# A change to a kernel

A Trainium2 kernel in raw Bass. Each change is traced through the code before it is run; then its result is given, and at the end why.

## The inputs

From the reference program:

~~~python
kernel_name = 'mk_vit_tower_postln_d2_tok_img1024_r4_194d34'
~~~

The reference program's inputs, by name, type and shape:

~~~text
x: float32 [8, 256, 64, 2]
L0_tok_log_dt: float32 [256]
L0_tok_inv_A_real: float32 [256, 64]
L0_tok_A_imag: float32 [256, 64]
L0_tok_B_ri: float32 [256, 64, 2]
L0_attn_Wqkv: float32 [256, 768]
L0_attn_Wout: float32 [256, 256]
L0_attn_head_scales: float32 [8]
L0_attn_head_dirs: float32 [8, 3]
L0_ffn_ln_g: float32 [256]
L0_ffn_ln_b: float32 [256]
L0_ffn_wq: float32 [256, 256]
L0_ffn_wk: float32 [256, 256]
L0_ffn_wv: float32 [256, 256]
L0_ffn_wo: float32 [256, 256]
L0_ffn_gate_w: float32 [8, 256]
L0_ffn_w1: float32 [8, 256, 1024]
L0_ffn_b1: float32 [8, 1024]
L0_ffn_w2: float32 [8, 1024, 256]
L0_ffn_b2: float32 [8, 256]
L1_attn_Wq: float32 [256, 128]
L1_attn_Wk: float32 [256, 128]
L1_attn_Wv: float32 [256, 256]
L1_attn_Wgk1: float32 [256, 16]
L1_attn_Wgk2: float32 [16, 128]
L1_attn_bgk2: float32 [128]
L1_attn_Wg: float32 [256, 256]
L1_attn_Wo: float32 [256, 256]
L1_attn_gw: float32 [64]
L1_ffn_W1: float32 [8, 256, 1024]
L1_ffn_b1: float32 [8, 1024]
L1_ffn_W2: float32 [8, 1024, 256]
L1_ffn_b2: float32 [8, 256]
L1_ffn_Wg: float32 [256, 8]
L1_ffn_bg: float32 [8]
~~~

## The kernel

This version passes the check below. Parts that the changes do not touch are left out, as marked.

~~~python
import numpy as np
from contextlib import ExitStack
import concourse.bass as bass
from concourse import mybir
fp32 = mybir.dt.float32
f32r = mybir.dt.float32r
bf16 = mybir.dt.bfloat16
i32 = mybir.dt.int32
u32 = mybir.dt.uint32
ALU = mybir.AluOpType
ACT = mybir.ActivationFunctionType
AX = mybir.AxisListType
P = 128
B, T, D = 8, 256, 256
N_STATE = 64
DC = D // P
LN_EPS = 1e-5
NEG = -1e30
class Counted:
    def __init__(self, eng, sem):
        self.eng, self.sem, self.n = eng, sem, 0
    def mark(self, ins):
        self.n += 1
        ins.then_inc(self.sem, 1)
        return ins
    def step(self, ins):
        self.mark(ins)
        self.eng.wait_ge(self.sem, self.n)
    def sync(self):
        if self.n:
            self.eng.wait_ge(self.sem, self.n)
class Weights:
    def __init__(self, nc, ctx, whole, io):
        def sb(name, shape):
            return ctx.enter_context(nc.sbuf_tensor(name, shape, fp32))
        def rows_view(ap):
            return ap.rearrange("(c p) n -> p c n", p=P)
        self.loaded = whole.enter_context(nc.semaphore("weights_loaded"))
# ... lines 39 to 70 left out
def s4_tokens(nc, ctx, whole, x, log_dt, inv_a_real, a_imag, b_ri, h0, ident, xs, weights):
    CH, HF, NB, NA = B, T // P, 64, 4
    HP, NG = P, 4
    GT = HP // NG
    M = CH * NA
    J = P // M
    TI = GT // J
    def sb(name, shape, dt=fp32):
        return ctx.enter_context(nc.sbuf_tensor(name, shape, dt))
    xin = sb("s4_x", [P, HF, CH, N_STATE, 2])
    bin_ = sb("s4_b", [P, HF, N_STATE, 2])
    ea = sb("s4_ea", [P, 2 + HF * N_STATE])
    ex = [sb(f"s4_ex{i}", [P, 2 + HF * N_STATE]) for i in range(3)]
    exi = sb("s4_exi", [P, 2 + HF * N_STATE], i32)
    aim = sb("s4_aim", [P, HF, N_STATE])
    q = [sb(f"s4_q{i}", [P, HF, N_STATE]) for i in range(5)]
    da = sb("s4_da", [P, 2, HF, N_STATE])
    cb = sb("s4_cb", [P, 2, CH, HF, N_STATE])
    ct = sb("s4_ct", [P, HF, CH, N_STATE])
    dat = sb("s4_dat", [P, 2, HP])
    cbt = sb("s4_cbt", [P, 2, CH, HP])
    pw = [sb(f"s4_pw{i}", [P, 2, GT, NB]) for i in range(2)]
    cs = [sb(f"s4_cs{i}", [P, 2, GT, CH, NA]) for i in range(2)]
    csn = [sb(f"s4_csn{i}", [P, GT, CH, NA]) for i in range(2)]
    dk = [sb(f"s4_dk{i}", [P, 2, HP]) for i in range(8)]
    dk2 = sb("s4_sq", [P, HP])
    t1, t2 = sb("s4_t1", [P, 2, GT, NB // 2]), sb("s4_t2", [P, 2, GT, NB // 2])
    pt1, pt2 = sb("s4_pt1", [P, 2, GT, 2 * CH]), sb("s4_pt2", [P, 2, GT, 2 * CH])
    out = [sb(f"s4_out{i}", [P, TI, NB]) for i in range(4)]
    ps = [ctx.enter_context(nc.psum_tensor(f"s4_ps{i}", [P, 512], fp32)) for i in range(8)]
# ... lines 101 to 113 stand in the diff
        dr, di = d[:, 0, :], d[:, 1, :]
        for _ in n:
            dr, di = dr.unsqueeze(len(dr.shape)), di.unsqueeze(len(di.shape))
        dr, di = dr.to_broadcast(shp), di.to_broadcast(shp)
        size = 1
        for k in n:
            size *= k
# ... lines 121 to 124 left out
        s.mark(v.tensor_tensor(u[0], src[0], dr, ALU.mult))
        s.mark(v.tensor_tensor(w[0], src[1], di, ALU.mult))
        s.mark(v.tensor_tensor(u[1], src[0], di, ALU.mult))
        s.step(v.tensor_tensor(w[1], src[1], dr, ALU.mult))
        s.mark(v.tensor_tensor(dst[0], u[0], w[0], ALU.subtract))
        s.step(v.tensor_tensor(dst[1], u[1], w[1], ALU.add))
    with nc.Block() as block:
        @block.sync
        def _(sp):
            sp.dma_start(ea[:, 0:HF], log_dt).then_inc(loaded, 16)
            sp.dma_start(ea[:, HF:].rearrange("p (f n) -> p f n", f=HF),
                         inv_a_real.rearrange("(f p) n -> p f n", p=P)).then_inc(loaded, 16)
            sp.dma_start(aim[:, :, :], a_imag.rearrange("(f p) n -> p f n", p=P)).then_inc(loaded, 16)
# ... lines 138 to 144 stand in the diff
                g, f = n // HF, n % HF
                sp.wait_ge(copied, n + 1)
                for j in range(J):
                    t0 = f * P + g * GT + j * TI
                    sp.dma_start(h0[t0:t0 + TI].rearrange("t c (a b) -> (c a) t b", b=NB),
                                 out[n % 4][j * M:(j + 1) * M, :, :]).then_inc(stored[n % 4], 16)
            for k in range(4):
                sp.wait_ge(stored[k], 16 * J * NG * HF // 4)
        @block.gpsimd
        def _(pool):
            nc.gpsimd.memset(ident[:, :], 0.0).then_inc(constants, 1)
# ... lines 156 to 168 stand in the diff
                cg, tok = cs[g % 2], slice(g * GT, (g + 1) * GT)
                if g >= 2:
                    pool.wait_ge(banks_full, g - 1)
                    pool.wait_ge(negated, g - 1)
                for i in range(2):
                    s.step(g_.tensor_copy(cg[:, i, :, :, 0], cbt[:, i, :, tok].rearrange("p c t -> p t c")))
                cmul(g_, s, (pt1, pt2), [cg[:, i, :, :, 1] for i in range(2)], [cg[:, i, :, :, 0] for i in range(2)],
                     dk[6][:, :, tok], [CH])
                cmul(g_, s, (pt1, pt2), [cg[:, i, :, :, 2:4] for i in range(2)],
                     [cg[:, i, :, :, 0:2] for i in range(2)], dk[7][:, :, tok], [CH, 2])
                pool.sem_inc(strides, 1)
            pool.wait_ge(zeroed, 16)
        @block.vector
        def _(dve):
            s = Counted(dve, steps)
            v = nc.vector
            dve.wait_ge(loaded, 16 * NLOAD)
# ... lines 186 to 197 left out
            for f in range(HF):
                s.mark(v.tensor_scalar(a[:, f, :], ea[:, HF + f * N_STATE:HF + (f + 1) * N_STATE],
                                       ea[:, f:f + 1], -0.5, ALU.mult, ALU.mult))
                s.mark(v.tensor_scalar(b[:, f, :], aim[:, f, :], ea[:, f:f + 1], 0.5, ALU.mult, ALU.mult))
            s.sync()
            s.mark(v.tensor_tensor(m[:, :, :], b[:, :, :], b[:, :, :], ALU.mult))
            s.step(v.tensor_scalar(dn[:, :, :], a[:, :, :], -1.0, 1.0, ALU.mult, ALU.add))
            s.mark(v.tensor_tensor(dn[:, :, :], dn[:, :, :], dn[:, :, :], ALU.mult))
            s.step(v.tensor_tensor(w[:, :, :], a[:, :, :], a[:, :, :], ALU.mult))
            s.mark(v.tensor_tensor(dn[:, :, :], dn[:, :, :], m[:, :, :], ALU.add))
            s.step(v.tensor_tensor(w[:, :, :], w[:, :, :], m[:, :, :], ALU.add))
            s.mark(v.reciprocal(dn[:, :, :], dn[:, :, :]))
# ... lines 210 to 228 stand in the diff
                cur, nxt = dk[k], dk[k + 1]
                s.mark(v.tensor_tensor(dk2[:, :], cur[:, 1, :], cur[:, 1, :], ALU.mult))
                s.step(v.tensor_tensor(nxt[:, 0, :], cur[:, 0, :], cur[:, 0, :], ALU.mult))
                s.mark(v.tensor_tensor(nxt[:, 0, :], nxt[:, 0, :], dk2[:, :], ALU.subtract))
                s.step(v.scalar_tensor_tensor(nxt[:, 1, :], cur[:, 0, :], 2.0, cur[:, 1, :], ALU.mult, ALU.mult))
            dve.sem_inc(squares, 1)
            for g in range(NG):
# ... lines 236 to 238 left out
                s.mark(v.memset(pg[:, 0, :, 0:1], 1.0))
# ... lines 240 to 244 left out
                dve.sem_inc(powers, 1)
        @block.scalar
        def _(act):
            for k in range(5):
                act.wait_ge(transposed, k + 1)
                for i in range(4 if k < 4 else 2):
                    n = 4 * k + i
                    dst = cbt[:, n // CH, n % CH, :] if n < 2 * CH else dat[:, n - 2 * CH, :]
                    last = nc.scalar.copy(dst, ps[k][:, i * P:(i + 1) * P])
# ... lines 254 to 260 left out
            for g in range(NG):
                if g + 1 < NG:
                    negate(g + 1)
                act.wait_ge(banks_full, g + 1)
                for f in range(HF):
                    n = HF * g + f
                    if n >= 4:
                        act.wait_ge(stored[n % 4], 16 * J * (n // 4))
                    nc.scalar.copy(out[n % 4][:, :, :], ps[n][:, :].rearrange("p (t b) -> p t b", b=NB))\
# ... lines 270 to 276 stand in the diff
                last = nc.tensor.transpose(ps[n // 4][:, (n % 4) * P:(n % 4 + 1) * P],
                                           src.rearrange("p f n -> p (f n)"), ident[:, :])
                if n % 4 == 3 or n == NT - 1:
                    last.then_inc(transposed, 1)
            pe.wait_ge(columns, 5)
            for g in range(NG):
                pe.wait_ge(powers, g + 1)
                pe.wait_ge(negated, g + 1)
                for i in range(TI):
                    for part in range(2):
                        for j in range(J):
                            t = j * TI + i
                            for f in range(HF):
                                rows = slice(64 * f, 64 * f + 64)
                                lhs = csn[g % 2][rows, t] if part else cs[g % 2][rows, 0, t]
                                last = nc.tensor.matmul(
                                    ps[HF * g + f][j * M:(j + 1) * M, i * NB:(i + 1) * NB],
# ... lines 294 to 329 left out
        return n // self.slots, n % self.slots
    def due(self, u, lag):
        end = u - lag
        return [end // self.quad] if 0 <= end < self.units and end % self.quad == self.quad - 1 else []
AV_LAG = 2
OUT_LAG = AV_LAG + 2
NORM_LAG = OUT_LAG + 1
PT_RING = 8
WARM = {"a0_stack": 50, "a1_stack": 50, "xf_t": 10, "h2_t": 40, "g_qk": 45, "p2_t": 40}
def main_loop(nc, ctx, whole, io, h0, x3, ident, weights):
    NTB = 4
    TOK = NTB * P
    PAIRS = B // 2
    F = 1024
    FT = F // P
    E_IT = 2
    NHG, DK, DV = 4, 32, 64
    att0 = Attention("a0", 8, 32, True)
    att1 = Attention("a1", 32, 8, False)
    def sb(name, shape, dt=fp32, c=ctx):
        return c.enter_context(nc.sbuf_tensor(name, shape, dt))
    def dram(name, shape):
        return nc.dram_tensor(name, shape, fp32).ap()
# ... lines 353 to 361 left out
    stats, mv = sb("stats", [P, NTB, 6]), sb("mv", [P, NTB, 2])
    rs = [sb(f"rs{i}", [P, 16]) for i in range(3)]
    w1, w2 = sb("w1", [P, E_IT, DC, F]), sb("w2", [P, E_IT, FT, D])
    b1r, b1c = sb("b1r", [E_IT * FT, P]), sb("b1c", [P, E_IT * FT])
# ... lines 366 to 371 left out
    acc = [sb(f"acc{i}", [P, T]) for i in range(2)]
# ... lines 373 to 382 left out
    hid = sb("hid", [P, E_IT, FT, T])
# ... lines 384 to 390 left out
    ps = [ctx.enter_context(nc.psum_tensor(f"ps{i}", [P, 512], fp32)) for i in range(8)]
    xs = {a.name: {k: dram(f"{a.name}_{k}_parts", (a.heads, 4, a.dim, TOK)) for k in "qk"} for a in (att0, att1)}
    sg = Signals(nc, ctx, "m")
    once = Signals(nc, whole, "w")
    done, go = once("done"), {k: once(f"go_{k}") for k in ("sp", "pe", "act", "pool")}
    constants, ready = once("constants"), once("ready")
# ... lines 397 to 407 left out
    def _(sp):
# ... lines 409 to 461 left out
        with sp.Fori(0, PAIRS) as j:
            for e in range(E_IT):
                sp.dma_start(w1[:, e, :, :], rows_view(io["L0_ffn_w1"][E_IT * j + e])).then_inc(sg("w_in"), 16)
                sp.dma_start(w2[:, e, :, :], rows_view(io["L0_ffn_w2"][E_IT * j + e])).then_inc(sg("w_in"), 16)
                sp.dma_start(b1r[e * FT:(e + 1) * FT, :],
# ... lines 467 to 474 left out
            for bb in range(2):
                sp.dma_start(x3[j + PAIRS * bb].rearrange("(k p) d -> p k d", p=P), hb[:, 2 * bb:2 * bb + 2, :])\
                    .then_inc(pair_io, 16)
            sp.sem_inc(done, 1)
            sp.wait_ge(go["sp"], 1)
            sp.sem_clear(go["sp"])
        sp.wait_ge(pair_io, pair_ready(PAIRS))
    @block.gpsimd
    def _(pool):
        g = nc.gpsimd
        g.memset(onesr[:, :], 1.0).then_inc(constants, 1)
        g.tensor_copy(identb[:, :], ident[:, :]).then_inc(constants, 1)
        g.memset(mask_s[:, :], 0.0).then_inc(constants, 1)
        g.memset(mask_t[:, :], 0.0).then_inc(constants, 1)
        g.memset(mask_g[:, :], 1.0).then_inc(constants, 1)
        pool.wait_ge(constants, 5)
        g.memset(mask_s[:, 2 * P:], NEG).then_inc(constants, 1)
        g.memset(mask_t[:, 0:P], NEG).then_inc(constants, 1)
        g.affine_select(out=mask_s[:, P:2 * P], in_=mask_s[:, P:2 * P], compare_op=ALU.is_ge, fill=NEG,
                        base=0, pattern=[[-1, P]], channel_multiplier=1).then_inc(constants, 1)
        g.affine_select(out=mask_t[:, P:2 * P], in_=mask_t[:, P:2 * P], compare_op=ALU.is_ge, fill=NEG,
                        base=0, pattern=[[1, P]], channel_multiplier=-1).then_inc(constants, 1)
        g.affine_select(out=mask_g[:, :], in_=mask_g[:, :], compare_op=ALU.is_ge, fill=0.0,
                        base=0, pattern=[[1, P]], channel_multiplier=-1).then_inc(constants, 1)
        for a in (att0, att1):
            g.memset(vpad[a.name][:, :, :, :, :], 0.0).then_inc(constants, 1)
        g.memset(sd[:, :, :], 0.0).then_inc(constants, 1)
        pool.wait_ge(constants, 13)
        for a in (att0, att1):
            for buf in range(2):
                for kt in range(2):
                    g.memset(vpad[a.name][:, buf, kt, :, a.dim:a.dim + 1], 1.0).then_inc(constants, 1)
        pool.wait_ge(constants, 21)
# ... lines 508 to 521 left out
        with pool.Fori(0, PAIRS) as j:
# ... lines 523 to 531 left out
            attention_feed(att1)
            pool.wait_ge(sg("h3"), 1)
            pool.sem_inc(done, 1)
            pool.wait_ge(go["pool"], 1)
            pool.sem_clear(go["pool"])
    @block.tensor
    def _(pe):
        mm = nc.tensor.matmul
        pe.wait_ge(ready, 1)
        pe.wait_ge(constants, 21)
        def keep_warm(n, bank=5):
            for _ in range(n):
                mm(ps[bank][:, 0:3 * P], identb[:, :], mask_s[:, :], start=True, stop=True)
        def transposes(src, name, after=None):
            if after:
                keep_warm(WARM.get(name, 0))
                pe.wait_ge(*after)
            for c in range(DC):
                for tb in range(NTB):
# ... lines 551 to 575 left out
        def attention(a):
# ... lines 577 to 620 left out
            def outputs_t(k):
# ... lines 622 to 624 left out
                for qb in range(2):
                    last = nc.tensor.transpose(ps[7][:, qb * P:(qb + 1) * P],
                                               acc[k % 2][:, qb * P:(qb + 1) * P], ident[:, :])
# ... lines 628 to 632 left out
                for qb in range(2):
                    last = nc.tensor.transpose(ps[6][0:a.group, qb * P:(qb + 1) * P],
                                               mx[:, g % 2, qb, 0:a.group], ident[:, :])
                last.then_inc(sg(n_ + "_mt_full"), 1)
            def after_scores(u):
                for k in a.due(u, OUT_LAG):
                    outputs_t(k)
                for k in a.due(u, AV_LAG):
                    values(k)
            pe.wait_ge(sg(n_ + "_v"), 2)
            if a.lanes > 1:
                pe.wait_ge(sg("ones_row"), 1)
            pe.wait_ge(sg(n_ + "_hi"), 4)
            pe.wait_ge(sg(n_ + "_lo"), 4)
            keep_warm(WARM[n_ + "_stack"])
            for p in range(a.groups + 2):
                gs, gt = p, p - 2
                if gs < a.groups:
# ... lines 651 to 666 left out
        def experts():
            pe.wait_ge(sg("w_in"), 16 * 4 * E_IT)
            nc.tensor.transpose(ps[6][:, 0:E_IT * FT], b1r[:, :], ident[0:E_IT * FT, 0:E_IT * FT])\
                .then_inc(sg("b1_full"), 1)
            pe.wait_ge(sg("xf_t_ev"), 2)
            n = 0
            for e in range(E_IT):
                mv_ = [tt[:, c, :].rearrange("p (b k t) -> p k b t", b=2, k=2)[:, e] for c in range(DC)]
                for f2 in range(FT // 2):
# ... lines 676 to 684 left out
            for e in range(E_IT):
                pe.wait_ge(sg("up_ev"), FT * (e + 1))
                for bb in range(2):
                    o = ps[(0, 1, 6, 7)[2 * e + bb]][:, 0:D]
                    for f in range(FT):
                        last = mm(o, hid[:, e, f, bb * P:(bb + 1) * P], w2[:, e, f, :], start=f == 0,
                                  stop=f == FT - 1)
                    last.then_inc(sg("down_full"), 1)
        def linear_attention():
# ... lines 694 to 709 left out
            keep_warm(WARM["g_qk"], bank=4)
            pe.wait_ge(sg("g_qk"), 2)
# ... lines 712 to 736 left out
        with pe.Fori(0, PAIRS) as j:
# ... lines 738 to 745 left out
            transposes(yb, "xf_t", (sg("xf"), 1))
            experts()
            transposes(ha, "h2_t", (sg("h2"), 1))
# ... lines 749 to 753 left out
    def _(act):
        sc = nc.scalar
        act.wait_ge(ready, 1)
        def transposed(name):
            act.wait_ge(sg(name + "_full"), 1)
            sc.copy(tt[:, 0, :], ps[0][:, :]).then_inc(sg(name + "_ev"), 1)
        def qkv(a):
            for n in range(4):
                act.wait_ge(sg(a.name + "_qk_full"), n + 1)
                sc.copy(hl[("q_hi", "k_hi")[n % 2]][:, n // 2, :], ps[2 + n][:, :]).then_inc(sg(a.name + "_hi"), 1)
            for n in range(2):
                act.wait_ge(sg(a.name + "_v_full"), n + 1)
                sc.copy(vb[:, 2 * n:2 * n + 2, :], ps[6 + n][:, :].rearrange("p (b d) -> p b d", b=2))\
                    .then_inc(sg(a.name + "_v"), 1)
        def attention(a):
            n_ = a.name
            def heads_out(k):
# ... lines 771 to 773 left out
                sc.copy(acc[k % 2][:, :], ps[4 + k % 2][:, 0:T]).then_inc(sg(n_ + "_acc"), 1)
            for u in range(a.units):
# ... lines 776 to 778 left out
                sc.activation(pt[u % PT_RING][:, :], ps[2 + u % 2][:, :], ACT.Exp).then_inc(sg(n_ + "_exp"), 1)
# ... lines 780 to 784 left out
        def experts():
            act.wait_ge(sg("b1_full"), 1)
            sc.copy(b1c[:, :], ps[6][:, 0:E_IT * FT]).then_inc(sg("b1_ev"), 1)
            act.wait_ge(sg("b1_ev"), 1)
            for n in range(E_IT * FT // 2):
                act.wait_ge(sg("up_full"), n + 1)
                for i in range(2):
                    f = 2 * n + i
                    sc.activation(hid[:, f // FT, f % FT, :], ps[2 + n % 4][:, i * T:(i + 1) * T], ACT.Gelu,
                                  bias=b1c[:, f:f + 1]).then_inc(sg("up_ev"), 1)
        def linear_attention():
            sc.preload_act_table_set("natural_log_exp_and_others")
            act.wait_ge(sg("g_u_full"), 1)
            sc.copy(u1[:, :], ps[4][0:16, :]).then_inc(sg("g_u"), 1)
            for tb in range(NTB):
                act.wait_ge(sg("g_vg_full"), tb + 1)
                o = ps[(6, 7, 0, 1)[tb]]
                sc.copy(vb[:, tb, :], o[:, 0:D]).then_inc(sg("g_vg"), 1)
                sc.copy(gb[:, tb, :], o[:, D:]).then_inc(sg("g_vg"), 1)
            act.wait_ge(sg("g_z"), 1)
            sc.activation(ge[:, :], ge[:, :], ACT.Exp).then_inc(sg("g_a"), 1)
            act.wait_ge(sg("g_a"), 1)
            sc.activation(ge[:, :], ge[:, :], ACT.Ln, bias=1.0).then_inc(sg("g_a"), 1)
            act.wait_ge(sg("g_d"), 1)
            sc.activation(ge[:, :], gz[:, :], ACT.Exp).then_inc(sg("g_a"), 1)
            sc.activation(gm[:, :], gz[:, :], ACT.Exp, scale=-1.0).then_inc(sg("g_a"), 1)
            act.wait_ge(sg("g_vg"), 8)
            sc.activation(yb[:, :, :], gb[:, :, :], ACT.Exp, scale=-1.0).then_inc(sg("g_a"), 1)
            sc.activation(dr[:, :], dr[:, :], ACT.Exp).then_inc(sg("g_dr"), 1)
            act.wait_ge(sg("g_kt_full"), 1)
            sc.copy(kT[:, :, :], ps[6][:, 0:2 * P].rearrange("p (b k) -> p b k", b=2)).then_inc(sg("g_kt"), 1)
            for tb in range(NTB):
                act.wait_ge(sg("g_o_full"), tb + 1)
                sc.activation(hb[:, tb, :], ps[(0, 1, 6, 7)[tb]][:, 0:D], ACT.Square).then_inc(sg("g_sq"), 1)
        with act.Fori(0, PAIRS) as j:
# ... lines 820 to 827 left out
            transposed("xf_t")
            experts()
            transposed("h2_t")
            linear_attention()
            transposed("p2_t")
# ... lines 833 to 835 left out
    def _(dve):
        v = nc.vector
        s = Counted(dve, once("prepare"))
        dve.wait_ge(wt.loaded, 16 * len(wt.loads))
        dve.wait_ge(constants, 1)
        wq = wt.wqkv0[:, :, 0:D].rearrange("p c (h k) -> p c h k", h=8)
        for c in range(DC):
# ... lines 843 to 845 left out
            s.step(v.tensor_tensor(gp[:, c], wt.dirs[:, :, :],
                                   gq[:, c, :].unsqueeze(2).to_broadcast([P, 8, 3]), ALU.mult))
# ... lines 848 to 856 left out
        def qkv(a):
            for n in range(4):
                dve.wait_ge(sg(a.name + "_hi"), n + 1)
                w = ("q", "k")[n % 2]
                v.tensor_tensor(hl[w + "_lo"][:, n // 2, :], ps[2 + n][:, :], hl[w + "_hi"][:, n // 2, :]
                                .bitcast(fp32), ALU.subtract).then_inc(sg(a.name + "_lo"), 1)
        def attention(a, s):
# ... lines 864 to 871 left out
            def rows(g):
# ... lines 873 to 877 left out
                v.tensor_tensor(lo, ps[6][0:a.group, 0:T], hi.bitcast(fp32), ALU.subtract)\
                    .then_inc(sg(n_ + "_rows"), 1)
            def normalise(k):
# ... lines 881 to 885 left out
                v.tensor_tensor(ob[:, 2 * bb:2 * bb + 2, h * a.dim:(h + a.quad) * a.dim]
                                .rearrange("p b (h d) -> p b h d", h=a.quad), o[:, :, :, 0:a.dim],
                                rc[:, 0:2 * a.quad].rearrange("p (b h) -> p b h", b=2).unsqueeze(3)
                                .to_broadcast([P, 2, a.quad, a.dim]), ALU.mult).then_inc(sg(n_ + "_norm"), 1)
# ... lines 890 to 901 left out
        def normalised(s, src, dst, root):
            for tb in range(NTB):
                s.mark(v.tensor_scalar(dst[:, tb, :], src[:, tb, :], mv[:, tb, 0:1], root[:, tb:tb + 1],
                                       ALU.subtract, ALU.mult))
        def layernorm(s, src, dst):
            for tb in range(NTB):
                s.mark(v.bn_stats(stats[:, tb, :], src[:, tb, :]))
            s.sync()
            for tb in range(NTB):
                s.mark(v.bn_aggr(mv[:, tb, :], stats[:, tb, :]))
# ... lines 912 to 918 left out
        def add_projection(s, name, resid, dst):
            for n in range(2):
                dve.wait_ge(sg(name + "_full"), n + 1)
                s.mark(v.tensor_tensor(dst[:, 2 * n:2 * n + 2, :],
# ... lines 923 to 925 left out
        def signal(s, name):
            s.sync()
            dve.sem_inc(sg(name), 1)
        def experts(s):
            for e in range(E_IT):
                for bb in range(2):
                    dve.wait_ge(sg("down_full"), 2 * e + bb + 1)
                    s.mark(v.tensor_tensor(yb[:, 2 * bb + e, :], ps[(0, 1, 6, 7)[2 * e + bb]][:, 0:D], b2b[:, e, :],
# ... lines 934 to 936 left out
        def linear_attention(s):
            dve.wait_ge(constants, 21)
            dve.wait_ge(sg("g_z_full"), 1)
            s.step(v.tensor_scalar(gz[:, :], ps[5][:, :], wt.bgk[:, 0:1], None, ALU.add))
            s.mark(v.tensor_scalar(gm[:, :], gz[:, :], 0.0, None, ALU.min))
            v.scalar_tensor_tensor(ge[:, :], gz[:, :], -1.0, gz[:, :], ALU.mult, ALU.min).then_inc(sg("g_z"), 1)
            dve.wait_ge(sg("g_a"), 2)
            s.step(v.tensor_tensor(gm[:, :], gm[:, :], ge[:, :], ALU.subtract))
            s.step(v.tensor_scalar(gm[:, :], gm[:, :], 1 / 16.0, None, ALU.mult))
            for bb in range(2):
                s.mark(v.tensor_tensor_scan(gG[:, bb * T:(bb + 1) * T], onesr[:, :], gm[:, bb * T:(bb + 1) * T],
# ... lines 948 to 950 left out
            for tb in range(NTB):
                s.mark(v.tensor_scalar(gz[:, tb * P:(tb + 1) * P], gG[:, tb * P:(tb + 1) * P], mid[tb], None,
                                       ALU.subtract))
            for bb in range(2):
                s.mark(v.tensor_tensor(dr[:, bb:bb + 1], mid[2 * bb + 1], mid[2 * bb], ALU.subtract))
# ... lines 956 to 959 left out
            v.scalar_tensor_tensor(qs[:, :], ps[2][:, :], DK ** -0.5, ge[:, :], ALU.mult, ALU.mult)\
                .then_inc(sg("g_qk"), 1)
            v.tensor_tensor(ks[:, :], ps[3][:, :], gm[:, :], ALU.mult).then_inc(sg("g_qk"), 1)
            for h in range(NHG):
                dve.wait_ge(sg("g_at_full"), h + 1)
                v.tensor_tensor(atm[:, h, :, :], ps[2 + h][:, :].rearrange("p (b t) -> p b t", b=NTB),
                                mask_g[:, :].unsqueeze(1).to_broadcast([P, NTB, P]), ALU.mult)\
# ... lines 967 to 969 left out
            for bb in range(2):
                for h in range(NHG):
                    r = slice(h * DK, (h + 1) * DK)
                    s.mark(v.tensor_scalar(sd[r, bb, h * DV:(h + 1) * DV],
# ... lines 974 to 981 left out
            s.step(v.tensor_tensor(gb[:, :, :].rearrange("p t (h d) -> p (t h) d", d=DV),
                                   gb[:, :, :].rearrange("p t (h d) -> p (t h) d", d=DV),
                                   wt.gwb[:, :].unsqueeze(1).to_broadcast([P, NTB * NHG, DV]), ALU.mult))
# ... lines 985 to 989 left out
            for tb in range(NTB):
                shape = [P, NHG, DV]
                s.mark(v.tensor_tensor(ob[:, tb, :].rearrange("p (h d) -> p h d", d=DV),
                                       ps[(0, 1, 6, 7)[tb]][:, 0:D].rearrange("p (h d) -> p h d", d=DV),
                                       rs[1][:, tb * NHG:(tb + 1) * NHG].unsqueeze(2).to_broadcast(shape),
# ... lines 995 to 998 left out
        with dve.Fori(0, PAIRS) as j:
            s = Counted(dve, sg("dve_steps"))
# ... lines 1001 to 1015 left out
            s.step(v.tensor_tensor(ob[:, :, :], ob[:, :, :], wt.lng[:, :].unsqueeze(1).to_broadcast([P, NTB, D]),
                                   ALU.mult))
            s.step(v.tensor_tensor(ob[:, :, :], ob[:, :, :], wt.lnb[:, :].unsqueeze(1).to_broadcast([P, NTB, D]),
# ... lines 1019 to 1028 left out
            transposed("xf_t")
# ... lines 1030 to 1032 left out
            transposed("h2_t")
            linear_attention(s)
            transposed("p2_t")
# ... lines 1036 to 1043 left out
            for k in go:
                dve.sem_inc(go[k], 1)
    block_ctx.close()
def expert_mixture(nc, ctx, io, x3, xs, ys, out, ident):
    NTB = B * T // P
    E, F = 8, 1024
    FT = F // P
    GRP, NG = 4, NTB // 4
    TILES = xs.shape[0] // P
# ... lines 1053 to 1059 stand in the diff
    acc = sb("x_acc", [P, NTB, D])
    xTr = sb("x_Tr", [P, 2, DC, GRP * P])
    w1, w2 = sb("x_w1", [P, E, DC, F]), sb("x_w2", [P, E, FT, D])
    xt, xtT = sb("x_xt", [P, XR, D]), sb("x_xtT", [P, 2, DC, P])
    raw = sb("x_raw", [P, 2, HALF])
    hT = sb("x_hT", [P, 2, FT, P])
    y = sb("x_y", [P, 2, D])
    pair = sb("x_pair", [P, GR, 2, D])
    wg, bg = sb("x_wg", [P, DC, E]), sb("x_bg", [P, E])
    b1r, b1c = sb("x_b1r", [E * FT, P]), sb("x_b1c", [P, E * FT])
    b2b = sb("x_b2b", [P, E, D])
    rank = sb("x_rank", [P, E])
    before, ones = sb("x_before", [P, P]), sb("x_ones", [P, P])
    lo, pr, eq, oh1, oh2, both, sa, sc_ = (sb(f"x_{n}", [P, NTB, E])
                                          for n in ("lo", "pr", "eq", "oh1", "oh2", "both", "sa", "sc"))
    m1, m2, ix, dd = (sb(f"x_{n}", [P, NTB]) for n in ("m1", "m2", "ix", "dd"))
    cnt, cum, cum2 = (sb(f"x_{n}", [P, E]) for n in ("cnt", "cum", "cum2"))
    cnti = sb("x_cnti", [P, E], i32)
    tile_no, past = sb("x_tile_no", [1, TILES, E]), sb("x_past", [1, TILES, E])
    tef, te = sb("x_tef", [1, TILES]), sb("x_te", [1, TILES], i32)
    slotf, slot = sb("x_slotf", [P, 2, NTB]), sb("x_slot", [P, 2, NTB], u32)
    stats, mv = sb("x_stats", [P, NTB, 6]), sb("x_mv", [P, NTB, 2])
    rs = [sb(f"x_rs{i}", [P, GRP]) for i in range(3)]
    ps = [ctx.enter_context(nc.psum_tensor(f"x_ps{i}", [P, 512], fp32)) for i in range(8)]
# ... lines 1084 to 1095 stand in the diff
            sp.dma_start(b2b[:, :, :], io["L1_ffn_b2"].partition_broadcast(P)).then_inc(sg("w_in"), 16)
            sp.wait_ge(sg("scattered"), 16 * 2 * NTB)
            def load_tile(i):
                if i >= XR:
                    sp.wait_ge(sg("xt_full"), i - XR + 1)
                sp.dma_start(xt[:, i % XR, :], xs[i * P:(i + 1) * P, :]).then_inc(sg(f"xt_in{i % XR}"), 16)
# ... lines 1102 to 1108 left out
            for g in range(NG):
                sp.wait_ge(sg("normed"), GRP * (g + 1))
                sp.dma_start(out[2 * g:2 * g + 2].rearrange("b (k p) d -> p (b k) d", p=P),
                             acc[:, g * GRP:(g + 1) * GRP, :]).then_inc(sg("stored"), 16)
            sp.wait_ge(sg("stored"), 16 * NG)
        @block.gpsimd
        def _(pool):
            g = nc.gpsimd
            g.iota(rank[:, :], pattern=[[1, E]], base=-E, channel_multiplier=0,
                   allow_small_or_imprecise_dtypes=True).then_inc(sg("constants"), 1)
            g.iota(tile_no[:, :, :], pattern=[[1, TILES], [0, E]], base=0, channel_multiplier=0,
                   allow_small_or_imprecise_dtypes=True).then_inc(sg("constants"), 1)
            g.memset(ones[:, :], 1.0).then_inc(sg("constants"), 1)
            pool.wait_ge(sg("constants"), 3)
            g.affine_select(out=before[:, :], in_=ones[:, :], compare_op=ALU.is_ge, fill=0.0, base=-1,
                            pattern=[[1, P]], channel_multiplier=-1).then_inc(sg("constants"), 1)
            pool.wait_ge(sg("slots"), 1)
            for g_ in range(NG):
                pool.wait_ge(sg(f"x_in{g_}"), 16)
            for tb in range(NTB):
                for k in range(2):
                    g.indirect_dma_start(out=xs[:, :], out_offset=bass.IndirectOffsetOnAxis(slot[:, k, tb:tb + 1], 0),
                                         in_=acc[:, tb, :], in_offset=None).then_inc(sg("scattered"), 16)
            pool.wait_ge(sg("y_out0"), 16 * ((TILES + 1) // 2))
            pool.wait_ge(sg("y_out1"), 16 * (TILES // 2))
            for tb in range(NTB):
                if tb >= GR:
                    pool.wait_ge(sg("combined"), tb - GR + 1)
                for k in range(2):
                    g.indirect_dma_start(out=pair[:, tb % GR, k, :], out_offset=None, in_=ys[:, :],
                                         in_offset=bass.IndirectOffsetOnAxis(slot[:, k, tb:tb + 1], 0))\
                        .then_inc(sg(f"pair_in{tb % GR}"), 16)
        @block.tensor
        def _(pe):
            mm, tr = nc.tensor.matmul, nc.tensor.transpose
            def group_t(g):
                pe.wait_ge(sg(f"x_in{g}"), 16)
                if g >= 2:
                    pe.wait_ge(sg("xT"), DC * (g - 1))
                for c in range(DC):
                    for k in range(GRP):
                        last = tr(ps[g % 2 * 2 + c][:, k * P:(k + 1) * P], acc[:, g * GRP + k, c * P:(c + 1) * P],
                                  ident[:, :])
                    last.then_inc(sg("xT_full"), 1)
            def scores(g):
                pe.wait_ge(sg("xT"), DC * (g + 1))
                for k in range(GRP):
                    tb = g * GRP + k
                    for c in range(DC):
# ... lines 1158 to 1166 stand in the diff
                scores(g)
            pe.wait_ge(sg("constants"), 4)
            pe.wait_ge(sg("both"), 1)
            flat = both[:, :, :].rearrange("p t e -> p (t e)")
            mm(ps[5][:, 0:NTB * E], before[:, :], flat, start=True, stop=True)
            mm(ps[5][:, NTB * E:2 * NTB * E], ones[:, :], flat, start=True, stop=True).then_inc(sg("counts_full"), 1)
# ... lines 1173 to 1179 left out
            pe.wait_ge(sg("b1"), 1)
            rows_t(0)
            pe.wait_ge(sg("te"), 1)
            pe.wait_ge(sg("w_in"), 16 * (2 * E + 1))
            expert = None
            for i in range(TILES + 1):
                last_expert = expert
                if i < TILES:
                    expert = pe.value_load(te[0:1, i:i + 1], min_val=0, max_val=E - 1)
# ... lines 1189 to 1199 left out
                if i:
                    pe.wait_ge(sg("hT"), FT * i)
                    if i >= 3:
                        pe.wait_ge(sg("y"), i - 2)
                    for f in range(FT):
                        last = mm(ps[4 + (i - 1) % 2][:, 0:D], hT[:, (i - 1) % 2, f, :],
                                  w2[:, bass.ds(last_expert, 1), f, :], start=f == 0, stop=f == FT - 1)
                    last.then_inc(sg("down_full"), 1)
                if i < TILES:
                    for h in range(2):
                        pe.wait_ge(sg("raw"), 2 * i + h + 1)
                        for k in range(KH):
                            last = tr(ps[2 + h][:, k * P:(k + 1) * P], raw[:, h, k * P:(k + 1) * P], ident[:, :])
                        last.then_inc(sg("hT_full"), 1)
# ... lines 1214 to 1227 stand in the diff
            sc.activation(dd[:, :], m2[:, :], ACT.Exp).then_inc(sg("exps"), 1)
            def rows_in(i):
                act.wait_ge(sg("xt_full"), i + 1)
                if i >= 2:
                    act.wait_ge(sg("up_full"), 2 * (i - 1))
                sc.copy(xtT[:, i % 2, :, :], ps[6 + i % 2][:, 0:D].rearrange("p (c t) -> p c t", c=DC))\
# ... lines 1234 to 1236 left out
            act.wait_ge(sg("b1"), 1)
            for i in range(TILES):
                if i + 1 < TILES:
                    rows_in(i + 1)
                expert = act.value_load(te[0:1, i:i + 1], min_val=0, max_val=E - 1)
                if i >= 2:
                    act.wait_ge(sg("down_full"), i - 1)
                for f in range(FT):
                    if f % KH == 0:
                        act.wait_ge(sg("hT_full"), 2 * i + f // KH + 1)
                    sc.activation(hT[:, i % 2, f, :], ps[2 + f // KH][:, f % KH * P:(f % KH + 1) * P], ACT.Relu,
                                  bias=b1c[:, bass.ds(expert * FT + f, 1)]).then_inc(sg("hT"), 1)
        @block.vector
        def _(dve):
            v = nc.vector
            s = Counted(dve, sg("dve_steps"))
# ... lines 1253 to 1258 stand in the diff
            s.step(v.tensor_tensor(lo[:, :, :], ps[4][:, 0:NTB * E].rearrange("p (t e) -> p t e", e=E),
                                   bg[:, :].unsqueeze(1).to_broadcast(shape), ALU.add))
            s.step(v.tensor_reduce(m1[:, :], lo[:, :, :], AX.X, ALU.max))
            v.tensor_tensor(lo[:, :, :], lo[:, :, :], over(m1[:, :]), ALU.subtract).then_inc(sg("shifted"), 1)
            dve.wait_ge(sg("exps"), 1)
            s.step(v.tensor_reduce(m1[:, :], pr[:, :, :], AX.X, ALU.add))
            s.step(v.reciprocal(m1[:, :], m1[:, :]))
            s.step(v.tensor_tensor(pr[:, :, :], pr[:, :, :], over(m1[:, :]), ALU.mult))
            for m, oh in ((m1, oh1), (m2, oh2)):
                s.step(v.tensor_reduce(m[:, :], pr[:, :, :], AX.X, ALU.max))
                s.step(v.tensor_tensor(eq[:, :, :], pr[:, :, :], over(m[:, :]), ALU.is_equal))
                s.step(v.tensor_tensor(eq[:, :, :], eq[:, :, :], rank[:, :].unsqueeze(1).to_broadcast(shape),
                                       ALU.mult))
                s.step(v.tensor_reduce(ix[:, :], eq[:, :, :], AX.X, ALU.min))
                s.step(v.tensor_tensor(oh[:, :, :], rank[:, :].unsqueeze(1).to_broadcast(shape), over(ix[:, :]),
# ... lines 1274 to 1278 left out
            v.tensor_tensor(m2[:, :], m2[:, :], m1[:, :], ALU.subtract).then_inc(sg("two"), 1)
            dve.wait_ge(sg("exps"), 2)
            s.step(v.tensor_scalar(m1[:, :], dd[:, :], 1.0, None, ALU.add))
            s.step(v.reciprocal(m1[:, :], m1[:, :]))
            s.mark(v.tensor_tensor(dd[:, :], dd[:, :], m1[:, :], ALU.mult))
            dve.wait_ge(sg("counts_full"), 1)
            inside = ps[5][:, 0:NTB * E].rearrange("p (t e) -> p t e", e=E)
            total = ps[5][:, NTB * E:2 * NTB * E].rearrange("p (t e) -> p t e", e=E)
            s.step(v.tensor_copy(sa[:, :, :], total))
            src, dst = sa, sc_
            for d in (1, 2, 4, 8):
                s.mark(v.tensor_copy(dst[:, 0:d, :], src[:, 0:d, :]))
# ... lines 1291 to 1297 left out
            for d in (1, 2, 4):
                s.mark(v.tensor_copy(b[:, 0:d], a[:, 0:d]))
                s.step(v.tensor_tensor(b[:, d:], a[:, d:], a[:, 0:E - d], ALU.add))
                a, b = b, a
            s.step(v.tensor_tensor(cnt[:, :], a[:, :], cnt[:, :], ALU.subtract))
            s.step(v.tensor_scalar(cnt[:, :], cnt[:, :], float(P), None, ALU.mult))
            s.step(v.tensor_tensor(src[:, :, :], src[:, :, :], total, ALU.subtract))
            s.step(v.tensor_tensor(src[:, :, :], src[:, :, :], inside, ALU.add))
            s.step(v.tensor_tensor(src[:, :, :], src[:, :, :], cnt[:, :].unsqueeze(1).to_broadcast(shape), ALU.add))
# ... lines 1307 to 1310 left out
            s.step(v.tensor_tensor(past[:, :, :], a[0:1, :].unsqueeze(1).to_broadcast([1, TILES, E]),
                                   tile_no[:, :, :], ALU.is_le))
            s.step(v.tensor_reduce(tef[:, :], past[:, :, :], AX.X, ALU.add))
            s.step(v.tensor_scalar(tef[:, :], tef[:, :], float(E - 1), None, ALU.min))
            v.tensor_copy(te[:, :], tef[:, :]).then_inc(sg("te"), 1)
            dve.wait_ge(sg("te"), 1)
            dve.wait_ge(sg("w_in"), 16 * (2 * E + 1))
            for i in range(TILES + 1):
# ... lines 1319 to 1324 left out
                if i:
                    j = i - 1
                    expert = dve.value_load(te[0:1, j:j + 1], min_val=0, max_val=E - 1)
                    dve.wait_ge(sg("down_full"), i)
                    if j >= 2:
# ... lines 1330 to 1343 stand in the diff
                    for k in range(g.start, g.stop):
                        s.mark(v.bn_aggr(mv[:, k, :], stats[:, k, :]))
                    s.sync()
                    x_, y_, a_ = (r[:, :] for r in rs)
                    s.step(v.tensor_scalar(x_, mv[:, g, 1], LN_EPS, None, ALU.add))
                    rsqrt_steps(s, v, x_, y_, a_)
                    for k in range(g.start, g.stop):
                        v.tensor_scalar(acc[:, k, :], acc[:, k, :], mv[:, k, 0:1], rs[1][:, k % GRP:k % GRP + 1],
                                        ALU.subtract, ALU.mult).then_inc(sg("normed"), 1)
                    dve.wait_ge(sg("normed"), g.stop)
def two_layers(nc, io, out):
    h0 = nc.dram_tensor("h0", (T, B, D), fp32).ap()
    x3 = nc.dram_tensor("x3", (B, T, D), fp32).ap()
    TOP, E = 2, 8
    slots = ((TOP * B * T + E * (P - 1)) // P) * P
    xs = nc.dram_tensor("x_slots", (slots, D), fp32).ap()
    ys = nc.dram_tensor("y_slots", (slots, D), fp32).ap()
    with ExitStack() as whole:
        ident = whole.enter_context(nc.sbuf_tensor("ident", [P, P], fp32))
        with ExitStack() as layers:
# ... lines 1364 to 1367 left out
            with ExitStack() as ctx:
                main_loop(nc, ctx, whole, io, h0, x3, ident, weights)
        with ExitStack() as ctx:
            expert_mixture(nc, ctx, io, x3, xs, ys, out, ident)
_UNUSED = ("L0_ffn_gate_w",)
def kernel(**inputs):
# ... lines 1374 to 1377 left out
    for name, value in inputs.items():
# ... lines 1379 to 1384 left out
        io[name] = nc.dram_tensor(f"in_{name}", a.shape, mybir.dt.from_np(a.dtype), kind="ExternalInput").ap()
# ... lines 1386 to 1388 left out
~~~

## The check

Each version is built for the chip and then run in the instruction-level simulator with its race detector on. The run must end, and the outputs must be finite and agree with the reference within bounds. A version can fail by a data race, a semaphore race, a deadlock, NaN or inf, wrong values, a read of memory that it has not written, or a refusal by the build. The simulator fills memory that was never written with NaN and refuses most reads of bytes that still belong to an earlier tile.

## Change 1, to the kernel above

~~~diff
--- before.py
+++ after.py
@@ -101,13 +101,13 @@
     def sem(n):
         return whole.enter_context(nc.semaphore(n))
     zero = sb("s4_zero", [P, D])
-    loaded, zeroed = sem("s4_loaded"), sem("s4_zeroed")
+    loaded, x_loaded, zeroed = sem("s4_loaded"), sem("s4_x_loaded"), sem("s4_zeroed")
     prepared, transposed, columns = sem("s4_prepared"), sem("s4_transposed"), sem("s4_columns")
     squares, powers, strides, negated = (sem(f"s4_{n}") for n in ("squares", "powers", "strides", "negated"))
     banks_full, copied = sem("s4_banks_full"), sem("s4_copied")
     stored = [sem(f"s4_stored{i}") for i in range(4)]
     steps, psteps, constants = sem("s4_steps"), sem("s4_psteps"), sem("s4_constants")
-    NLOAD = 6
+    NLOAD = 4
     NT = 2 + 2 * CH
     def cmul(v, s, temps, dst, src, d, n):
         shp = [P, GT] + n
@@ -138,7 +138,7 @@
             sp.dma_start(bin_[:, :, :, :], b_ri.rearrange("(f p) n r -> p f n r", p=P)).then_inc(loaded, 16)
             for f in range(HF):
                 sp.dma_start(xin[:, f].rearrange("p c n r -> p c (n r)"),
-                             x[:, f * P:(f + 1) * P].rearrange("c p n r -> p c (n r)")).then_inc(loaded, 16)
+                             x[:, f * P:(f + 1) * P].rearrange("c p n r -> p c (n r)")).then_inc(x_loaded, 16)
             for dst, src in weights.loads:
                 sp.dma_start(dst, src).then_inc(weights.loaded, 16)
             for n in range(HF * NG):
@@ -156,13 +156,28 @@
             pool.wait_ge(constants, 1)
             nc.gpsimd.affine_select(out=ident[:, :], in_=ident[:, :], compare_op=ALU.not_equal, fill=1.0,
                                     base=0, pattern=[[-1, P]], channel_multiplier=1).then_inc(constants, 1)
+            g_ = nc.gpsimd
+            s = Counted(pool, psteps)
+            pool.wait_ge(loaded, 16 * NLOAD)
+            pool.wait_ge(x_loaded, 16 * HF)
+            xr, xi = xin[:, :, :, :, 0], xin[:, :, :, :, 1]
+            shape = [P, HF, CH, N_STATE]
+            br = bin_[:, :, :, 0].unsqueeze(2).to_broadcast(shape)
+            bi = bin_[:, :, :, 1].unsqueeze(2).to_broadcast(shape)
+            cbr = cb[:, 0].rearrange("p c f n -> p f c n")
+            cbi = cb[:, 1].rearrange("p c f n -> p f c n")
+            s.step(g_.tensor_scalar(bin_[:, :, :, :], bin_[:, :, :, :], 2.0, None, ALU.mult))
+            s.mark(g_.tensor_tensor(cbr, xr, br, ALU.mult))
+            s.step(g_.tensor_tensor(ct[:, :, :, :], xi, bi, ALU.mult))
+            s.step(g_.tensor_tensor(cbr, cbr, ct[:, :, :, :], ALU.subtract))
+            s.mark(g_.tensor_tensor(cbi, xr, bi, ALU.mult))
+            s.step(g_.tensor_tensor(ct[:, :, :, :], xi, br, ALU.mult))
+            g_.tensor_tensor(cbi, cbi, ct[:, :, :, :], ALU.add).then_inc(prepared, 1)
             nc.gpsimd.memset(zero[:, :], 0.0).then_inc(constants, 1)
             pool.wait_ge(constants, 3)
             rows = xs.shape[0] // P
             pool.dma_start(xs.rearrange("(p r) d -> p r d", p=P),
                            zero[:, :].unsqueeze(1).to_broadcast([P, rows, D])).then_inc(zeroed, 16)
-            g_ = nc.gpsimd
-            s = Counted(pool, psteps)
             pool.wait_ge(columns, 5)
             pool.wait_ge(squares, 1)
             for g in range(NG):
@@ -210,19 +225,8 @@
             s.step(v.tensor_scalar(w[:, :, :], w[:, :, :], -1.0, 1.0, ALU.mult, ALU.add))
             s.mark(v.tensor_tensor(da[:, 0, :, :], w[:, :, :], dn[:, :, :], ALU.mult))
             s.mark(v.scalar_tensor_tensor(da[:, 1, :, :], b[:, :, :], 2.0, dn[:, :, :], ALU.mult, ALU.mult))
-            xr, xi = xin[:, :, :, :, 0], xin[:, :, :, :, 1]
-            shape = [P, HF, CH, N_STATE]
-            br = bin_[:, :, :, 0].unsqueeze(2).to_broadcast(shape)
-            bi = bin_[:, :, :, 1].unsqueeze(2).to_broadcast(shape)
-            cbr = cb[:, 0].rearrange("p c f n -> p f c n")
-            cbi = cb[:, 1].rearrange("p c f n -> p f c n")
-            s.step(v.tensor_scalar(bin_[:, :, :, :], bin_[:, :, :, :], 2.0, None, ALU.mult))
-            s.mark(v.tensor_tensor(cbr, xr, br, ALU.mult))
-            s.step(v.tensor_tensor(ct[:, :, :, :], xi, bi, ALU.mult))
-            s.step(v.tensor_tensor(cbr, cbr, ct[:, :, :, :], ALU.subtract))
-            s.mark(v.tensor_tensor(cbi, xr, bi, ALU.mult))
-            s.step(v.tensor_tensor(ct[:, :, :, :], xi, br, ALU.mult))
-            v.tensor_tensor(cbi, cbi, ct[:, :, :, :], ALU.add).then_inc(prepared, 1)
+            s.sync()
+            dve.sem_inc(prepared, 1)
             dve.wait_ge(columns, 5)
             s.step(v.tensor_copy(dk[0][:, :, :], dat[:, :, :]))
             for k in range(7):
@@ -270,7 +274,7 @@
                         .then_inc(copied, 1)
         @block.tensor
         def _(pe):
-            pe.wait_ge(prepared, 1)
+            pe.wait_ge(prepared, 2)
             pe.wait_ge(constants, 2)
             for n in range(NT):
                 src = cb[:, n // CH, n % CH] if n < 2 * CH else da[:, n - 2 * CH]
@@ -1053,7 +1057,7 @@
     HALF = F // 2
     KH = FT // 2
     XR = 4
-    GR = 4
+    GR = 8
     def sb(name, shape, dt=fp32):
         return ctx.enter_context(nc.sbuf_tensor(name, shape, dt))
     sg = Signals(nc, ctx, "x")
@@ -1084,12 +1088,12 @@
     with nc.Block() as block:
         @block.sync
         def _(sp):
+            for g in range(NG):
+                sp.dma_start(acc[:, g * GRP:(g + 1) * GRP, :],
+                             x3[2 * g:2 * g + 2].rearrange("b (k p) d -> p (b k) d", p=P)).then_inc(sg(f"x_in{g}"), 16)
             sp.dma_start(wg[:, :, :], io["L1_ffn_Wg"].rearrange("(c p) e -> p c e", p=P)).then_inc(sg("small"), 16)
             sp.dma_start(bg[:, :], io["L1_ffn_bg"].partition_broadcast(P)).then_inc(sg("small"), 16)
             sp.dma_start(b1r[:, :], io["L1_ffn_b1"].rearrange("e (c p) -> (e c) p", p=P)).then_inc(sg("small"), 16)
-            for g in range(NG):
-                sp.dma_start(acc[:, g * GRP:(g + 1) * GRP, :],
-                             x3[2 * g:2 * g + 2].rearrange("b (k p) d -> p (b k) d", p=P)).then_inc(sg(f"x_in{g}"), 16)
             for e in range(E):
                 sp.dma_start(w1[:, e], io["L1_ffn_W1"][e].rearrange("(c p) n -> p c n", p=P)).then_inc(sg("w_in"), 16)
                 sp.dma_start(w2[:, e], io["L1_ffn_W2"][e].rearrange("(c p) n -> p c n", p=P)).then_inc(sg("w_in"), 16)
@@ -1158,9 +1162,9 @@
                         last = mm(ps[4][:, tb * E:(tb + 1) * E], xTr[:, g % 2, c, k * P:(k + 1) * P], wg[:, c, :],
                                   start=c == 0, stop=c == DC - 1)
                 last.then_inc(sg("scores_full"), 1)
+            group_t(0)
             pe.wait_ge(sg("small"), 48)
             tr(ps[6][:, 0:E * FT], b1r[:, :], ident[0:E * FT, 0:E * FT]).then_inc(sg("b1_full"), 1)
-            group_t(0)
             for g in range(NG):
                 if g + 1 < NG:
                     group_t(g + 1)
@@ -1214,14 +1218,13 @@
         @block.scalar
         def _(act):
             sc = nc.scalar
-            act.wait_ge(sg("b1_full"), 1)
-            sc.copy(b1c[:, :], ps[6][:, 0:E * FT]).then_inc(sg("b1"), 1)
             for g in range(NG):
                 if g >= 2:
                     act.wait_ge(sg("scores_full"), g - 1)
-                for c in range(DC):
-                    act.wait_ge(sg("xT_full"), DC * g + c + 1)
-                    sc.copy(xTr[:, g % 2, c, :], ps[g % 2 * 2 + c][:, :]).then_inc(sg("xT"), 1)
+                act.wait_ge(sg("xT_full"), DC * g + 1)
+                sc.copy(xTr[:, g % 2, 0, :], ps[g % 2 * 2][:, :]).then_inc(sg("xT"), 1)
+            act.wait_ge(sg("b1_full"), 1)
+            sc.copy(b1c[:, :], ps[6][:, 0:E * FT]).then_inc(sg("b1"), 1)
             act.wait_ge(sg("shifted"), 1)
             sc.activation(pr[:, :, :], lo[:, :, :], ACT.Exp).then_inc(sg("exps"), 1)
             act.wait_ge(sg("two"), 1)
@@ -1253,6 +1256,11 @@
             shape = [P, NTB, E]
             def over(ap):
                 return ap.unsqueeze(2).to_broadcast(shape)
+            for g in range(NG):
+                if g >= 2:
+                    dve.wait_ge(sg("scores_full"), g - 1)
+                dve.wait_ge(sg("xT_full"), DC * g + 2)
+                v.tensor_copy(xTr[:, g % 2, 1, :], ps[g % 2 * 2 + 1][:, :]).then_inc(sg("xT"), 1)
             dve.wait_ge(sg("small"), 48)
             dve.wait_ge(sg("constants"), 4)
             dve.wait_ge(sg("scores_full"), NG)
@@ -1330,14 +1338,18 @@
                         dve.wait_ge(sg(f"y_out{j % 2}"), 16 * (j // 2))
                     v.tensor_tensor(y[:, j % 2, :], ps[4 + j % 2][:, 0:D], b2b[:, bass.ds(expert, 1), :]
                                     .rearrange("p o d -> p (o d)"), ALU.add).then_inc(sg("y"), 1)
-            for tb in range(NTB):
-                dve.wait_ge(sg(f"pair_in{tb % GR}"), 32 * (tb // GR + 1))
-                s.step(v.scalar_tensor_tensor(acc[:, tb, :], pair[:, tb % GR, 0, :], m1[:, tb:tb + 1],
-                                              acc[:, tb, :], ALU.mult, ALU.add))
-                s.step(v.scalar_tensor_tensor(acc[:, tb, :], pair[:, tb % GR, 1, :], dd[:, tb:tb + 1],
-                                              acc[:, tb, :], ALU.mult, ALU.add))
-                dve.sem_inc(sg("combined"), 1)
-                s.mark(v.bn_stats(stats[:, tb, :], acc[:, tb, :]))
+            for tb in range(1, NTB, 2):
+                two = (tb - 1, tb)
+                for k, share in ((0, m1), (1, dd)):
+                    for t in two:
+                        if k == 0:
+                            dve.wait_ge(sg(f"pair_in{t % GR}"), 32 * (t // GR + 1))
+                        s.mark(v.scalar_tensor_tensor(acc[:, t, :], pair[:, t % GR, k, :], share[:, t:t + 1],
+                                                      acc[:, t, :], ALU.mult, ALU.add))
+                    s.sync()
+                dve.sem_inc(sg("combined"), 2)
+                for t in two:
+                    s.mark(v.bn_stats(stats[:, t, :], acc[:, t, :]))
                 if tb % GRP == GRP - 1:
                     g = slice(tb - GRP + 1, tb + 1)
                     s.sync()
~~~

### Trace

1. Hunks in order.
 - s4 names: new semaphore `x_loaded`; `NLOAD` 6 to 4.
 - sync loads of `xin` now increment `x_loaded`.
 - gpsimd: the products into `cb` and `ct`, with `bin_` doubled, move here; `s = Counted(pool, psteps)` is created earlier.
 - vector: that block goes; `s.sync()` and `dve.sem_inc(prepared, 1)` replace it.
 - tensor: `prepared` wait 1 to 2.
 - expert part: `GR` 4 to 8 (`x_pair`, `pair_in*`).
 - sync: `x3` loads come first.
 - tensor: `group_t(0)` before the `b1r` transpose into `ps[6]`.
 - scalar: copies only `c=0` of `xTr`; the `b1c` copy comes later.
 - vector: copies `c=1` of `xTr`, incrementing the same `xT`.
 - vector: combine loop in pairs, `combined` by 2.

2. Load counts. `loaded` now receives `log_dt`, `inv_a_real`, `a_imag` and `bin_`: 4 × 16 = 64 = `16 * NLOAD`. `x_loaded` receives HF = 2 loads, 32, and the pool waits for `16 * HF`. Both waits ask for the full total, so partial DMA increments cannot satisfy them early.

3. Do the products keep their order on gpsimd? `bin_` doubling is `s.step`, so it is complete before `br` and `bi` are read. `cbr` is marked and `ct` stepped, then the subtraction is stepped. `cbi` is marked, `ct` rewritten by a step, and the final add increments `prepared`. The rewrite of `ct` follows the stepped subtraction that read it. All operands are SBUF fp32, legal for GpSimd. The later `cmul` uses the same Counted object, so `psteps` counts carry on.

4. `prepared`: the pool gives one, the vector one after `s.sync()` has covered both `da` writes. Value 2 needs both, and nothing else printed increments it; `pe.wait_ge(prepared, 2)` orders `cb` and `da` before the transposes. The vector's later `columns` wait remains. Lines 186 to 197 are left out; the removed block held all its printed uses of `xin`.

5. Space for `GR = 8`: `x_pair` is 8 × 2 × 256 × 4 = 16384 bytes. In KiB the large ones are acc 16, xTr 8, w1 64, w2 64, xt 4, xtT 2, raw 4, hT 8, y 2, pair 16, b2b 8: 196 KiB = 200704 bytes. TILES = 5112 // 128 = 39. The small ones: wg 64, bg 32, b1r 512, b1c 256, rank 32, before and ones 1024, eight score tiles 4096, four [P,16] tiles 256, cnt/cum/cum2/cnti 128, tile_no and past 2496, tef and te 312, slotf and slot 256, stats 384, mv 128, rs 48, ident 512: 10536. Total 211240, against about 208 KiB usable, so about 1,600 bytes remain on the printed allocations.

6. Combine loop. Trip tb=1 handles t=0 and 1: waits `pair_in0 >= 32` and `pair_in1 >= 32`, k=0 for both, sync, k=1 for both, sync, `combined` = 2, then bn_stats. The gather for tb=8 waits `combined >= 1`; only the jump to 2 meets it, after slots 0 and 1 are read. Gather tb=9 waits for 2. At t=8 the wait is 32 × 2 on `pair_in0`, the full total for that slot. The last trip is t=14, 15, with value 64. No wait asks for more than is given: tb=15 waits for 8, and eight increments exist after t=7.

7. Reordered `x3` loads and `group_t(0)`: each has its own `x_in{g}` semaphore at 16, so load order is immaterial. The `ps[6]` transpose is followed by `b1_full`, the ACT copy, and `b1`; PE has `pe.wait_ge(sg("b1"), 1)` before `rows_t(0)`. Could the later `b1c` copy deadlock? ACT's loop needs `scores_full` up to 2 and `xT_full` up to 7, none of which depends on `b1`. That closes.

8. `xT` has two producers now. PE order is `group_t(0)`, the b1 transpose, then for g=0 `group_t(1)` followed by `scores(0)`. `group_t(1)` has no `xT` wait, since that is for `g >= 2`. So `xT_full` may reach 4 before PE stands at `pe.wait_ge(sg("xT"), DC * (g + 1))`, which is `xT >= 2` for g=0.

9. ACT's trips: g=0 waits `xT_full >= 1`, copies, `xT` +1. g=1 waits `xT_full >= 3`, copies, +1. `scores_full` holds ACT only from g=2. The vector's trips: g=0 waits `xT_full >= 2`, copies `xTr[:, 0, 1, :]`, +1; g=1 waits `xT_full >= 4`. Does any line hold ACT's second copy behind the vector's first? None printed: the two engines run independent streams, and the Trainium skill's overview says that engines run in parallel and synchronise only through semaphores.

10. Hence `xT = 2` may be ACT g0 + DVE g0 (intended), or ACT g0 + ACT g1 with the vector still in, or before, its first copy. DVE g0 + DVE g1 is the mirrored case. The wait cannot tell them apart. In the second case `scores(0)` reads `xTr[:, 0, 1, ...]` while the vector writes it or before it has.

11. The same count guards banks: `group_t(2)` waits `xT >= DC * (2 - 1) = 2`, then overwrites `ps[0]` and `ps[1]`. With ACT's two increments, `ps[1]` may still be under the vector's read. In program order `scores(0)` and `group_t(2)` share that threshold of 2, so neither repairs the other. At g=3, `xT >= 8` is the total and is met only by all eight, so the last score group is sound. A middle wait, `scores(1)` at 4, is also ambiguous: ACT's third copy needs `scores_full >= 1`, and once `scores(0)` has passed, ACT g0, g1, g2 plus DVE g0 make 4 with DVE g1 absent, given that `group_t(2)` has filled its bank.

12. Weighing. The load split, the gpsimd move, the space and the pair loop close. The fault is `xT`, incremented from ACT and the vector with no order between them, while PE waits on partial sums. On typical timing the vector's g0 copy probably finishes before ACT's g1 copy, as its `xT_full >= 2` comes before 3, so values may well be right. A detector that follows order rather than luck would meet the ambiguous wait at `scores(0)`; the data race on `xTr` and on bank `ps[1]` is its consequence and the second choice. The forecast is a semaphore race.

Verdict before the run: it fails with a semaphore race (chance of passing: 6 in 100).

### Result

The version failed with a semaphore race.

~~~text
SemaphoreRace: Activation (I-8245) increments semaphore 224:x_xT from 2 to 3 and is not ordered after PE (I-4478)'s wait for it >= 2, which can be met by DVE (I-11028) (incremented it to 2) and also by this update: on hardware the wait may pass after either.
~~~

## Trying a fix

Steps 8 to 11 already found this: `x_xT` is incremented by Activation and DVE, and PE's wait for `>= 2` passes after DVE's update to 2 or Activation's from 2 to 3. A repair must count each copier separately at both `scores` and `group_t`.

~~~diff
--- before.py
+++ after.py
@@ -1149,5 +1149,6 @@
                 pe.wait_ge(sg(f"x_in{g}"), 16)
                 if g >= 2:
-                    pe.wait_ge(sg("xT"), DC * (g - 1))
+                    pe.wait_ge(sg("xT"), g - 1)
+                    pe.wait_ge(sg("xT_v"), g - 1)
                 for c in range(DC):
                     for k in range(GRP):
@@ -1156,5 +1157,6 @@
                     last.then_inc(sg("xT_full"), 1)
             def scores(g):
-                pe.wait_ge(sg("xT"), DC * (g + 1))
+                pe.wait_ge(sg("xT"), g + 1)
+                pe.wait_ge(sg("xT_v"), g + 1)
                 for k in range(GRP):
                     tb = g * GRP + k
@@ -1261,5 +1263,5 @@
                     dve.wait_ge(sg("scores_full"), g - 1)
                 dve.wait_ge(sg("xT_full"), DC * g + 2)
-                v.tensor_copy(xTr[:, g % 2, 1, :], ps[g % 2 * 2 + 1][:, :]).then_inc(sg("xT"), 1)
+                v.tensor_copy(xTr[:, g % 2, 1, :], ps[g % 2 * 2 + 1][:, :]).then_inc(sg("xT_v"), 1)
             dve.wait_ge(sg("small"), 48)
             dve.wait_ge(sg("constants"), 4)
~~~

Each semaphore now has one producer, whose later increments follow the counted ones. `scores(g)` asks for g + 1 copies from each engine and `group_t(g)` for g - 1, so both halves of `xTr` and both banks are covered; each reaches 4 in total, and no cycle appears. The risks are one more semaphore against the limit, a left-out wait on `xT` above 4, and a fault later in the expert part that this one hid. Chance of passing: 86 in 100.

The patched version passed the check.

The run confirms that counting each copier apart removes the race, and that nothing later in the check fails; the patched version was not run on a chip. The patch cures the fault. It keeps the split copy, and no overlap of the change is given up: PE still waits for both halves, now by name. The cost is one semaphore and one more wait in each of `scores` and `group_t`. No other printed place needs mending. Separate counts are not the only repair, although the text before the patch says that a repair must use them: ordering each engine's copy for group g + 1 after the other engine's increment for group g would also meet the rule.

## Why change 1 failed

The rule behind the message: for this wait, with increments of 1, an increment that it did not count is safe only when ordered after that wait or after the increments that it counted. Before the change ACT alone incremented `xT`, in queue order, so each value named exact copies.

A chip could be harmed (not run): engines synchronise only through semaphores, so two ACT copies could release `scores(0)` before the vector writes its half, or let `group_t(2)` overwrite `ps[1]` under the vector's read, a bank collision.

The trace in hindsight. The forecast before the first run was right, and steps 8 to 10 decided it. The message shows the vector making 2 and ACT making 3, the order step 12 called typical by a guess at timing. One slip, in step 6: "eight increments exist after t=7". There are four, each `dve.sem_inc(sg("combined"), 2)`; the value is 8, so its conclusion stands. Step 5's 211240 bytes recounts, and the patched version keeps `GR = 8` and passed, so space was no fault. Step 11's second hazard, on `ps[1]` at `group_t(2)`, is closed in the patched version by its waits on `xT` and `xT_v` there. Step 4 noted left-out lines 186 to 197; the passing run shows no fault from them.

To carry over. When work that increments one semaphore by 1 each time is split over two engines, check every wait below the total: each increment that it did not count, from either engine, must be ordered after the wait or after the increments that it counted. A mix can break this too, as step 11's three ACT copies and one vector copy do at `scores(1)`. Where neither order holds, add one or give each engine its own semaphore.
